# A change to a kernel

A Trainium2 kernel in raw Bass. Each change is traced through the code before it is run; then its result is given, and at the end why.

## The inputs

The reference program's inputs, by name, type and shape:

~~~text
L0_attn_x: float32 [4, 512, 128]
L0_attn_W_dq: float32 [64, 128]
L0_attn_W_uq: float32 [128, 64]
L0_attn_W_dkv: float32 [64, 128]
L0_attn_W_uk: float32 [128, 64]
L0_attn_W_uv: float32 [128, 64]
L0_attn_W_o: float32 [128, 128]
L0_ffn_router_w: float32 [128, 8]
L0_ffn_w0_kernel: float32 [8, 128, 688]
L0_ffn_w1_kernel: float32 [8, 128, 688]
L0_ffn_wo_kernel: float32 [8, 688, 128]
L1_attn_Wq: float32 [128, 128]
L1_attn_Wk: float32 [128, 128]
L1_attn_Wv: float32 [128, 128]
L1_attn_Wo: float32 [128, 128]
L1_attn_bo: float32 [128]
L1_ffn_Wr1: float32 [128, 32]
L1_ffn_br1: float32 [32]
L1_ffn_Wr2: float32 [32, 8]
L1_ffn_br2: float32 [8]
L1_ffn_Ws1: float32 [128, 512]
L1_ffn_bs1: float32 [512]
L1_ffn_Ws2: float32 [512, 128]
L1_ffn_bs2: float32 [128]
L1_ffn_We1: float32 [8, 128, 512]
L1_ffn_be1: float32 [8, 512]
L1_ffn_We2: float32 [8, 512, 128]
L1_ffn_be2: float32 [8, 128]
~~~

## The kernel

This version passes the check below. Parts that the changes do not touch are left out, as marked.

~~~python
from contextlib import ExitStack
import concourse.bass as bass
from concourse import mybir
F32 = mybir.dt.float32
F32R = mybir.dt.float32r
F16 = mybir.dt.float16
U32 = mybir.dt.uint32
I32 = mybir.dt.int32
BF16 = mybir.dt.bfloat16
ALU = mybir.AluOpType
ACT = mybir.ActivationFunctionType
AX = mybir.AxisListType.X
P = 128
BATCH, SEQ, C = 4, 512, 128
TOK = BATCH * SEQ
TILES = TOK // P
QT = SEQ // P
BLOCKS = TOK // 512
EPS = 1e-5
G, E = 8, 8
GTOK = TOK // G
CAP = (int(2.0 * GTOK / E) + 3) // 4 * 4
HID0 = 688
HCH = -(-HID0 // P)
# ... lines 25 to 29 left out
SLOTS = E * CAP
# ... lines 31 to 34 left out
SPLIT_AT = {c: [(slice(0, 2), slice(2 * HP * k, min(2 * HP * (k + 1), HAT[-1])))] for k, c in enumerate(SPLIT_STEPS)}
# ... lines 36 to 44 left out
TURN = [2, 4]
# ... lines 46 to 54 left out
STATIC = E
SLOTS1 = 256
SPARE = TOP * TOK // SLOTS1 - 1
# ... lines 58 to 62 left out
TILE_ORDER = [0, 1] + [v for n in range(6) for v in (STATIC + 2 * n, STATIC + 2 * n + 1, 2 + n)] + list(range(STATIC + 12, STATIC + SPARE))
# ... lines 64 to 72 left out
GROUPS1 = 8
# ... lines 74 to 77 left out
QUADS = NH // 4
UNITS = BATCH * QUADS
POWER_NORMS = tuple(range(2, 2 + BLOCKS)) + tuple(range(2 + BLOCKS, 2 + 2 * BLOCKS)) + (4 * BLOCKS + 2, 4 * BLOCKS + 3)
# ... lines 81 to 136 left out
    def step(self, ins):
        self.need(self.mark(ins))
# ... lines 139 to 150 left out
def program(nc, a, const, out):
    ctx = ExitStack()
    with ctx:
# ... lines 154 to 157 left out
        def over(name, under, skip, shape, dt):
            return nc.alloc_sbuf_tensor_at(name, shape, dt, offset=where[under] + skip)
# ... lines 160 to 175 left out
        X = sb("X", [P, TILES, C])
# ... lines 177 to 179 left out
        XTH = over("xt_high", "normed", 4 * TOK, [P, TOK], F32R)
# ... lines 181 to 199 left out
        at = [(2 * HW0 + HCH * C) * n for n in range(2)]
        w_f = [warena[:, o:o + 2 * HW0].rearrange("p (k h) -> p k h", k=2) for o in at]
        wo_s = [warena[:, o + 2 * HW0:o + 2 * HW0 + HCH * C].rearrange("p (c m) -> p c m", c=HCH) for o in at]
        wide = sb("wide", [P, TILES, SLOTS])
        wide_r = over("wide_r", "wide", 0, [P, TILES, SLOTS], F32R)
        cmb = sb("cmb", [P, 4, SLOTS])
        XNH = over("xn_high", "cmb", 0, [P, TILES, C], F32R)
        XNL = over("xn_low", "normed", 0, [P, TILES, C], F32R)
        XTL = over("xt_low", "cmb", 0, [P, TOK], F32R)
        wo_h = over("wo_high", "aarena", 4 * EARLY * HID1, [P, 2, HCH, C], F32R)
        w_h = over("w_high", "aarena", 4 * (EARLY * HID1 + 2 * HCH * C), [P, 2, HW0], F32R)
        ei = sb("ei", [P, E, G, CAP])
        eo = sb("eo", [P, G, E, CAP])
        ei_h = over("ei_high", "ei", 0, [P, E, G, CAP], F32R)
        w_l = [over(f"w_low{n}", "warena", 4 * o, [P, 2, HW0], F32R) for n, o in enumerate(at)]
        wo_l = [over(f"wo_low{n}", "warena", 4 * (o + 2 * HW0), [P, HCH, C], F32R) for n, o in enumerate(at)]
        hid0_f = normed[:, 0:RING0 * 512].rearrange("p (c s) -> p c s", c=RING0)
        hid0_l = over("hid0_low", "normed", 0, [P, RING0, 512], F32R)
        hid0_h = over("hid0_high", "normed", 4 * RING0 * 512, [P, RING0, 512], F32R)
# ... lines 219 to 227 left out
        u1l = over("u1_low", "u1", 0, [P, E1, HID1], F32R)
        d1l = over("d1_low", "d1", 0, [P, E1, ICH, C], F32R)
        ei_l = over("ei_low", "d1", 0, [P, E, G, CAP], F32R)
        u1h = over("u1_high", "aarena", 0, [P, E1, HID1], F32R)
        d1h = over("d1_high", "warena", 0, [P, E1, ICH, C], F32R)
        eo_f = eo[:, :, :, :].rearrange("p g e c -> p (g e c)")
        h1 = eo_f[0:RH + 1, 0:TOK]
        wide_f = wide[:, :, :].rearrange("p t s -> p (t s)")
        def wide_part(k, n):
            return wide_f[:, 1024 * k:1024 * k + n]
        hid_h = over("hid_high", "wide", 0, [P, RING, SLOTS1], F32R)
# ... lines 239 to 245 stand in the diff
        token16 = sb("token16", [P, TILES], F16)
        a16, b16 = [sb(n, [P, PAIRS1], F16) for n in ("a16", "b16")]
        y_t = over("y_turned", "ei", 0, [P, 2, ROWS1, C], F32)
        x_t = over("x_rows", "ei", 12288, [P, X_RING, ROWS1, C], F32)
        xh = over("x_high", "ei", 6144, [P, 3, SLOTS1], F32R)
        xl = over("x_low", "ei", 9216, [P, 3, SLOTS1], F32R)
        y_s = over("y_cols", "ei", 4096, [P, 2, SLOTS1], F32)
        spare_at = [("normed", 0), ("eo", 0), ("wide", 8 * RING * SLOTS1), ("eo", 8192)]
        spare_uh = [over(f"spare_uh{n}", u, o, [P, HID1], F32R) for n, (u, o) in enumerate(spare_at)]
        spare_ul = [over(f"spare_ul{n}", u, o + 2048, [P, HID1], F32R) for n, (u, o) in enumerate(spare_at)]
        spare_dh = [over(f"spare_dh{n}", u, o + 4096, [P, ICH, C], F32R) for n, (u, o) in enumerate(spare_at)]
        spare_dl = [over(f"spare_dl{n}", u, o + 6144, [P, ICH, C], F32R) for n, (u, o) in enumerate(spare_at)]
# ... lines 258 to 270 left out
        y_d = nc.dram_tensor("y_d", ((STATIC + SPARE) * SLOTS1, C), F32).ap()
        awk, at = {}, 0
        for n, rows, cols in (("dq", KVL, C), ("uq", C, KVL), ("dkv", KVL, C), ("uk", C, KVL), ("uv", C, KVL),
# ... lines 274 to 276 left out
            awk[n] = eo_f[0:rows, at:at + cols]
            at += cols
# ... lines 279 to 292 left out
        va = [eo_f[:, 512 * n:512 * n + 512].rearrange("p (t r v) -> p t r v", t=QT, r=4) for n in range(4)]
# ... lines 294 to 298 left out
        o_T = over("o_T", "nm", 0, [P, 4 * P], F32)
# ... lines 300 to 317 left out
        def experts_of(bank, at, n):
            return bank[:, at:at + n * E].rearrange("p (t e) -> p t e", e=E)
# ... lines 320 to 323 left out
        gates_p, key_p = [experts_of(B[5], n * TILES * E, TILES) for n in range(2)]
        m12_p = experts_of(B[5], 2 * TILES * E, PAIRS1)
        m1_p, m2_p = [experts_of(B[5], n * TILES * E, TILES) for n in (2, 3)]
        rest_p = experts_of(B[5], 3 * TILES * E, TILES)
        x_in, ident_in, const_in, aw_in, f0_in, f1_in, consts_up, zeros_up, x_out = [
            sem(n) for n in "x_in ident_in const_in aw_in f0_in f1_in consts_up zeros_up x_out".split()]
        vec_self, pool_self = sem("vec_self"), sem("pool_self")
        prep_ps, prep_sb = sem("prep_ps"), sem("prep_sb")
        ln = sems("ln", "var std xn xt_ps xt xl")
        split_h, split_l, d1_in = sem("split_h"), sem("split_l"), sem("d1_in")
        mx0 = sems("mx0", "xh xlo w_in0 w_in1 wo_in0 wo_in1 wh wl oh ol m1 p1 m1c p2 gates gt cmb el hh rest")
        F0 = ("logits shifted ex disp disp_ps up gelu hid down eo eot_ps eot ct_ps ct out x")
        F1 = ("xn_out ones_row h1_ps h1 logits shifted ex m ranked oh table idx spare dlt tanh up silu hi rest down "
              "sh xg0 xg1 xg2 xg3 xt xh xl ys turned taken y_out0 y_out1 sw0 sw1 sw2 sw3 yg0 yg1 yg2 yg3 got x")
        AT = ("v_ps v va a_full a_hi a_free mx_ps mx nm_hi nm nm_dma st exp masked pv os heads")
        MX = "qkv_ps qkv prod made sc_ps sub ex pv_free pv o o_out rows ot_ps ot out_ps x"
        PH = [sems("f0a", F0), sems("at0", AT), sems("f0b", F0),
              sems("f1", F1), sems("at1", MX)]
        PH.append(dict(PH[3]))
        for half, s in enumerate(PH):
            s["half"] = half
            s["split"] = {3: 0, 5: 1}.get(half)
            s["pass"] = {0: 0, 2: 1}.get(half)
            s["pass1"] = {3: 0, 5: 1}.get(half)
        PER1 = dict(xn_out=64, ones_row=1, h1_ps=4, h1=4, logits=1, shifted=1, ex=1, m=1, ranked=1, oh=PAIRS1 // OH_CHUNK, table=1, idx=1,
                    spare=1, dlt=1, tanh=1, up=ICH * UNITS1, silu=ICH * UNITS1, hi=TILES1,
                    rest=ICH * UNITS1, down=UNITS1, sh=UNITS1 - TILES1, xt=STATIC + SPARE, xh=STATIC + SPARE, xl=STATIC + SPARE,
                    ys=STATIC + SPARE, turned=UNITS1, taken=UNITS1,
                    y_out0=16 * -(-(STATIC + SPARE) // 2), y_out1=16 * ((STATIC + SPARE) // 2),
                    yg0=128, yg1=128, yg2=128, yg3=128, got=GROUPS1, x=BLOCKS)
        for r in range(X_RING):
            PER1[f"xg{r}"] = 16 * ROWS1 * len(range(r, STATIC + SPARE, X_RING))
        for r in range(SPARE_RING):
            PER1[f"sw{r}"] = 64 * len(range(r, SPARE, SPARE_RING))
        def n1(s, name, n):
            return n + s["pass1"] * PER1[name]
        def projected(n):
            return EARLY_QK[n % 2] if isinstance(n, int) and n < 6 else 6
        def maxima_bank(u, g):
            return B[EARLY_ROWS[g % 2]] if isinstance(u, int) and u == 0 else B[g % 2]
        block = ctx.enter_context(nc.Block())
        x_turned = B[4][:, 0:SLOTS1]
        def head_products(queries, slot, q0, q1):
# ... lines 367 to 384 left out
        def _(sp):
            sp.dma_start(IDENT, const[:, 0:P]).then_inc(ident_in, 16)
            xv = a["L0_attn_x"].rearrange("b (t p) c -> p (b t) c", p=P)
            for q in range(4):
                sp.dma_start(X[:, 4 * q:4 * q + 4, :], xv[:, 4 * q:4 * q + 4, :]).then_inc(x_in, 16)
# ... lines 390 to 430 left out
            def mixing(s):
                with sp.Fori(0, BATCH) as i:
                    for n in range(4):
                        sp.wait_ge(s["o"], 4 * i + n + 1)
                        sp.dma_start(heads_d[bass.ds(i, 1), :, P * n:P * n + P, :].rearrange("b h p d -> p (b h) d"),
                                     o_all[:, bass.ds(4 * i + n, 1), :].rearrange("p t (h d) -> p (t h) d", h=NH))\
                          .then_inc(s["o_out"], 16)
                    sp.wait_ge(s["o_out"], 64 * i + 64)
                    rows = heads_d[bass.ds(i, 1), :, :, :].rearrange("b h s d -> (b h s d)")
                    sp.dma_start(o_rows[:, bass.ds(4 * i, 4), :], rows.rearrange("(t p c) -> p t c", p=P, c=C))\
                      .then_inc(s["rows"], 16)
            def mixture1(s):
# ... lines 443 to 456 left out
                def y_rows(v):
                    sp.wait_ge(s["taken"], n1(s, "taken", v + 1))
                    rows = slice(SLOTS1 * TILE_ORDER[v], SLOTS1 * (TILE_ORDER[v] + 1))
                    sp.dma_start(y_d[rows, :].rearrange("(s p) c -> p s c", p=P), y_t[:, v % 2, :, :])\
# ... lines 461 to 468 left out
                for v in range(TILES1):
# ... lines 470 to 473 left out
                    y_rows(v)
# ... lines 475 to 485 left out
            mixing(PH[4])
            mixture1(PH[5])
            for q in range(4):
                sp.wait_ge(PH[5]["x"], n1(PH[5], "x", q + 1))
                sp.dma_start(out.rearrange("b (t p) c -> p (b t) c", p=P)[:, 4 * q:4 * q + 4, :],
                             X[:, 4 * q:4 * q + 4, :]).then_inc(x_out, 16)
            sp.wait_ge(x_out, 64)
        @block.gpsimd
        def _(pool):
# ... lines 495 to 501 left out
            def token_low(s):
                for q in range(BLOCKS):
                    pool.wait_ge(mx0["xh"], BLOCKS * s["pass"] + q + 1)
# ... lines 505 to 514 left out
            def low_parts(s):
                def pair(i, last=False):
                    for n in range(2):
                        e = E * s["pass"] + 2 * i + n
                        for k, (rows, c) in enumerate(((HP, slice(0, HCH - 1)), (HSZ[-1], slice(HCH - 1, HCH)))):
# ... lines 520 to 525 left out
                        if not (last and n == 1):
                            gate(4 * i + 2 * n + 2, 1 - n)
                            for piece, cols in enumerate(SPLIT_AT.values()):
# ... lines 529 to 546 left out
            def inverse_root(t0, t1, part):
                pool.wait_ge(ln["var"], part)
                pool.tensor_tensor(rstd[:, t0:t1], std[:, t0:t1], neg_half[:, t0:t1], ALU.pow).then_inc(ln["std"], 1)
            def early_roots():
                for q in range(BLOCKS):
                    inverse_root(4 * q, 4 * q + 4, POWER_NORMS[q])
            def values(s):
                def fill(b, j):
                    pool.tensor_copy(va[j][:, :, :, 0:HD],
                                     vtok[:, bass.ds(4 * b, 4), 4 * HD * j:4 * HD * (j + 1)]
                                     .rearrange("p t (r d) -> p t r d", r=4)).then_inc(s["va"], 1)
                pool.wait_ge(s["v"], 4)
                for j in range(4):
                    ins = pool.memset(va[j][:, :, :, :], 0.0)
                ch.step(ins)
                for j in range(4):
                    pool.memset(va[j][:, :, :, HD:HD + 1], 1.0)
                for j in range(4):
                    fill(0, j)
                zero = pool.to_reg(0.0)
                def mask(u, x0, x1):
                    for x in range(x0, x1):
                        kt, rp = x // 2, x % 2
                        block = pt[:, kt, 2 * rp:2 * rp + 2, P * kt:P * kt + P]
                        pool.wait_ge(s["exp"], 8 * u + x + 1)
                        pool.affine_select(block, block, [[0, 2], [1, P]], ALU.is_ge, zero, base=0, channel_multiplier=-1)\
                            .then_inc(s["masked"], 1)
                mask(0, 0, 8)
                for u in range(1, UNITS - 3):
                    mask(u, 0, 3)
# ... lines 577 to 590 stand in the diff
                    pool.tensor_tensor(*head_products(q_t[:, j, :], j, NH - POOL_HEADS, NH), ALU.mult).then_inc(s["prod"], 1)
                def weigh(u, j):
                    pool.wait_ge(s["ex"], u + 1)
                    if not (isinstance(u, int) and u < 2):
                        pool.wait_ge(s["pv_free"], u - 1)
                    p4 = pr_t[:, j, :, :].unsqueeze(2).to_broadcast([P, NH, HD, NH])
                    v4 = kvT_t[:, j, 1, :, :].unsqueeze(1).to_broadcast([P, NH, HD, NH])
                    pool.tensor_tensor(pvp[:, j % 2, :].rearrange("p (q d k) -> p q d k", q=NH, d=HD), p4, v4, ALU.mult)\
                        .then_inc(s["pv"], 1)
                def step(u, j, last=False):
                    if not last:
# ... lines 602 to 607 stand in the diff
                        step(4 * i + n, n)
                for n in range(4):
                    step(12 + n, n, last=(n == 3))
                weigh(15, 3)
                inverse_root(0, TILES - QT, POWER_NORMS[-2])
                inverse_root(TILES - QT, TILES, POWER_NORMS[-1])
            def bias_row(s):
                pool.memset(h1[RH:RH + 1, :], 1.0).then_inc(s["ones_row"], 1)
            def split_weights():
                for n in range(EARLY, SPLITS):
# ... lines 618 to 629 left out
            def mixture1(s):
                if s["pass1"] == 1:
                    pool.wait_ge(ln["std"], POWER_NORMS[-1])
                    pool.wait_ge(ln["xt"], BLOCKS * s["half"] + 1)
                    bias_row(s)
                pool.wait_ge(s["idx"], n1(s, "idx", 1))
                pool.wait_ge(s["xn_out"], n1(s, "xn_out", 16 * BLOCKS))
                for v in range(STATIC + SPARE):
                    if v >= X_RING:
                        pool.wait_ge(s["xt"], n1(s, "xt", v - X_RING + 1))
                    for k in range(ROWS1):
                        at = ROWS1 * TILE_ORDER[v] + k
                        pool.indirect_dma_start(x_t[:, v % X_RING, k, :], None, xn_d[:, :],
                                                bass.IndirectOffsetOnAxis(ap=idx_u[:, at:at + 1], axis=0))\
                            .then_inc(s[f"xg{v % X_RING}"], 16)
# ... lines 645 to 655 stand in the diff
            first_low(PH[0])
            low_parts(PH[0])
            early_roots()
            values(PH[1])
            token_low(PH[2])
            first_low(PH[2])
# ... lines 662 to 668 stand in the diff
            roots = 0
            def norm_std(t0, t1):
                nonlocal roots
                roots += 1
                while roots in POWER_NORMS:
                    roots += 1
                act.wait_ge(ln["var"], roots)
                act.activation(std[:, t0:t1], std[:, t0:t1], ACT.Sqrt).then_inc(ln["std"], 1)
            def plain_rows(s, q, bank):
                act.wait_ge(ln["xt_ps"], BLOCKS * s["half"] + q + 1)
                act.activation(XT[:, 512 * q:512 * q + 512], bank, ACT.Copy).then_inc(ln["xt"], 1)
# ... lines 680 to 695 left out
            def mixture0(s, first):
# ... lines 697 to 700 left out
                for q in range(BLOCKS):
                    act.wait_ge(ln["xn"], TILES * s["half"] + 4 * q + 4)
                    act.activation(XNH[:, 4 * q:4 * q + 4, :], XN[:, 4 * q:4 * q + 4, :], ACT.Copy).then_inc(mx0["xh"], 1)
# ... lines 704 to 762 left out
            def slots_turned(s, g):
                act.wait_ge(s["eot_ps"], g + 1)
                act.activation(ei[:, g, :, :].rearrange("p a b -> p (a b)"), B[g % 2], ACT.Copy)\
                   .then_inc(s["eot"], 1)
            def mixture1(s, f):
                def high_rows(q):
                    act.wait_ge(ln["xt_ps"], BLOCKS * s["half"] + q + 1)
                    act.activation(XTH[:, 512 * q:512 * q + 512], B[TURNED1[s["pass1"]][q]], ACT.Copy).then_inc(ln["xt"], 1)
# ... lines 771 to 824 left out
                def shared(w):
                    act.wait_ge(s["down"], n1(s, "down", w + 1))
                    act.wait_ge(s["turned"], n1(s, "turned", w - 1))
                    act.activation(y_s[:, w % 2, :], B[6 + w % 2][:, 0:SLOTS1], ACT.Identity, bias=be2c[:, E:E1])\
                       .then_inc(s["sh"], 1)
                def inputs(w):
                    act.wait_ge(s["xt"], n1(s, "xt", w + 1))
                    if w >= 3:
                        act.wait_ge(s["up"], n1(s, "up", ICH * (w - 2)))
                    act.activation(xh[:, w % 3, :], x_turned, ACT.Copy).then_inc(s["xh"], 1)
# ... lines 835 to 848 left out
            def attention(s, f, after):
# ... lines 850 to 865 left out
                def step(u, j, base, do, turned={}):
                    n = base
                    for x in range(8):
                        kt, rp = x // 2, x % 2
                        q0 = P * kt
                        act.wait_ge(s["st"], 8 * u + x + 1)
                        act.activation(pt[:, kt, 2 * rp:2 * rp + 2, q0:SEQ], pairs[1 + rp][:, :, q0:SEQ],
                                       ACT.Exp, scale=SCALE).then_inc(s["exp"], 1)
                        if x in turned:
                            plain_rows(after, turned[x], B[TURNED0[1][turned[x]]])
                        if x in (0, 4) and "a" in do:
                            hi(n, x // 4)
                            n += 1
                        if x == 1 and "o" in do:
                            act.wait_ge(s["pv"], u)
                            act.activation(osb, B[7], ACT.Copy).then_inc(s["os"], 1)
                        if x == 2 and "m" in do:
                            max_hi(n, u + 1, (j + 1) % 4)
                            n += 1
# ... lines 885 to 910 left out
                step(13, 1, 58, "mo")
                step(14, 2, 60, "mo", {4: 0, 6: 1})
                step(15, 3, 62, "o", {0: 2})
                act.wait_ge(s["pv"], UNITS)
                act.activation(osb, B[7], ACT.Copy).then_inc(s["os"], 1)
            def mixing(s):
# ... lines 917 to 928 left out
                def turned(b):
# ... lines 930 to 951 left out
                with act.Fori(0, BATCH - 2) as i:
                    for n in range(4):
                        evacuate(4 * i + n + 7, (n + 3) % 4)
                        if n == 2:
                            turned(i)
# ... lines 957 to 961 left out
                turned(BATCH - 2)
                turned(BATCH - 1)
# ... lines 964 to 968 left out
            mixing(PH[4])
            mixture1(PH[5], PH[4])
        @block.vector
        def _(dve):
# ... lines 973 to 985 left out
            def norm_stats(t0, t1):
                nonlocal parts
                for t in range(t0, t1):
                    ins = dve.bn_stats(stats[:, t, :], X[:, t, :])
# ... lines 990 to 995 left out
            def norm_apply(t0, t1, part):
                dve.wait_ge(ln["std"], part)
                if part not in POWER_NORMS:
                    ch.step(dve.reciprocal(rstd[:, t0:t1], std[:, t0:t1]))
                for t in range(t0, t1):
                    dve.tensor_scalar(XN[:, t, :], X[:, t, :], mv[:, t, 0:1], rstd[:, t:t + 1], ALU.subtract, ALU.mult)\
                       .then_inc(ln["xn"], 1)
            def low_rows(s, q):
                dve.wait_ge(ln["xt"], BLOCKS * s["half"] + q + 1)
                cols = slice(512 * q, 512 * q + 512)
                dve.tensor_tensor(XTL[:, cols], B[TURNED1[s["pass1"]][q]], XTH[:, cols].bitcast(F32), ALU.subtract)\
                   .then_inc(ln["xl"], 1)
# ... lines 1008 to 1027 left out
            def place_of(ps, one_hot, at):
                return dve.scalar_tensor_tensor(at[:, :, :], ps, 1.0, one_hot[:, :, :], ALU.add, ALU.mult)
            def mixture0(s, first):
# ... lines 1031 to 1070 left out
                def pair(i, first=False):
                    for n in range(2):
                        for c in range(HCH):
# ... lines 1074 to 1082 left out
                            if c in TURN:
                                at = 4 * i + 2 * n + TURN.index(c)
                                dve.wait_ge(s["ct_ps"], at + 1)
                                dve.tensor_copy(wide[:, bass.ds(at, 1), :].rearrange("p t s -> p (t s)"), B[5 + TURN.index(c)])\
# ... lines 1087 to 1091 left out
            def add_half(s, q, ps):
                dve.wait_ge(s["out"], q + 1)
                xq = X[:, 4 * q:4 * q + 4, :].rearrange("p t c -> p (t c)")
# ... lines 1095 to 1100 left out
            def places1(s):
# ... lines 1102 to 1113 left out
                for m, at in ((m1, m1_p), (m2, m2_p)):
                    ins = dve.tensor_tensor(at, slot, m[:, :, :], ALU.mult)
# ... lines 1116 to 1149 left out
            def products(s, u, j, heads):
# ... lines 1151 to 1153 left out
                dve.tensor_tensor(*head_products(B[2 + j % 2][:, 0:heads * HD], j, 0, heads), ALU.mult).then_inc(s["made"], 1)
# ... lines 1155 to 1180 left out
            def mixture1(s, f, after):
# ... lines 1182 to 1213 left out
                def expert_out(w):
                    dve.wait_ge(s["down"], n1(s, "down", w + 1))
                    if w >= 2:
                        dve.wait_ge(s["turned"], n1(s, "turned", w - 1))
                    if w == FIRST_SPARE:
                        dve.wait_ge(s["spare"], n1(s, "spare", 1))
                    dve.tensor_scalar(y_s[:, w % 2, :], B[6 + w % 2][:, 0:SLOTS1], bias(w), None, ALU.add).then_inc(s["ys"], 1)
                def take(w):
                    dve.wait_ge(s["turned"], n1(s, "turned", w + 1))
                    if w >= TILES1:
                        t = ROWS1 * (w - TILES1)
                        xq = X[:, t:t + ROWS1, :].rearrange("p t c -> p (t c)")
                        dve.scalar_tensor_tensor(xq, B[5][:, 0:SLOTS1], 0.5, xq, ALU.mult, ALU.add).then_inc(s["taken"], 1)
# ... lines 1227 to 1229 left out
                    dve.tensor_copy(y_t[:, w % 2, :, :].rearrange("p s c -> p (s c)"), B[5][:, 0:SLOTS1]).then_inc(s["taken"], 1)
                def inputs(w):
                    dve.wait_ge(s["xh"], n1(s, "xh", w + 1))
                    dve.tensor_tensor(xl[:, w % 3, :], x_turned, xh[:, w % 3, :].bitcast(F32), ALU.subtract).then_inc(s["xl"], 1)
                def lows(w, between):
                    for c in range(ICH):
                        if c == ICH - 1 and w < TILES1:
                            high(w)
                        low(w, c)
                        if c == 1 and between < TILES1:
                            inputs(between)
                def gathered(g):
                    dve.wait_ge(s["taken"], n1(s, "taken", TILES1 + g + 1))
                    dve.wait_ge(s[f"yg{g % 4}"], n1(s, f"yg{g % 4}", 64 * (g // 4 + 1)))
# ... lines 1244 to 1250 stand in the diff
                    ins.then_inc(s["got"], 1)
                dve.wait_ge(s["tanh"], n1(s, "tanh", 1))
                dve.tensor_scalar(w1t[:, :], e2t[:, :], 0.25, 0.25, ALU.mult, ALU.add)
                ch.step(dve.tensor_scalar(w2t[:, :], e2t[:, :], -0.25, 0.25, ALU.mult, ALU.add))
                inputs(0)
                lows(0, 1)
                inputs(2)
                for w in range(UNITS1):
                    if 0 < w <= TILES1:
                        expert_out(w - 1)
# ... lines 1261 to 1270 left out
                def complete(q):
                    dve.wait_ge(s["got"], n1(s, "got", 2 * q + 2))
# ... lines 1273 to 1279 left out
                if s["pass1"] == 1:
                    complete(0)
                    for g in range(3, GROUPS1):
# ... lines 1283 to 1306 left out
            def attention(s, f):
# ... lines 1308 to 1319 left out
                def maxima(u, j, g):
                    r, blocks = MAXIMA[g]
                    dve.wait_ge(s["mx_ps"], NMAX * u + g + 1)
                    at = 0
                    for qt in blocks:
                        n = P * (qt + 1)
                        part = maxima_bank(u, g)[:, at:at + n]
                        ins = dve.tensor_tensor_reduce(part, part, CAUSAL[:, SEQ - n:SEQ], 1.0, NEG, ALU.add, ALU.max,
                                                       mx[:, j % 2, qt, r:r + 1])
                        at += n
                    ins.then_inc(s["mx"], 1)
                def heads_out(n, u):
                    dve.wait_ge(s["a_full"], n + 1)
                    if not (isinstance(u, int) and u == 0):
                        dve.wait_ge(s["heads"], u)
# ... lines 1335 to 1338 left out
                def heads_add(n, u, b, j):
# ... lines 1340 to 1342 left out
                    xs = X[:, bass.ds(4 * b, 4), cols]
                    dve.tensor_tensor(xs, xs, o4, ALU.add).then_inc(s["heads"], 1)
                def step(u, b, j, base, do, stats_of={}, apply_to={}):
                    n = base
                    for x in range(8):
                        if "b" in do:
                            maxima(u + 2, (j + 2) % 4, MAX_FIRST[x])
                        if x == 7 and "o" in do:
                            heads_add(n - 1, u - 1, b if j else b - 1, (j + 3) % 4)
                        if x in (1, 5) and "a" in do:
                            split(n, u + 3, (j + 3) % 4, x // 4)
                            n += 1
                        if x == 3 and "m" in do:
                            max_lo(n, u + 1, (j + 1) % 4)
# ... lines 1357 to 1364 stand in the diff
                            apply(apply_to[x])
                        if x == 6 and "o" in do:
                            heads_out(n, u - 1)
                            n += 1
                        if "b" in do and x in MAX_SECOND:
                            maxima(u + 2, (j + 2) % 4, MAX_SECOND[x])
                dve.sem_inc(s["mx"], 1)
                def block(q):
                    add_half(f, q, B[OUT0[f["pass"]][q]])
                    norm_stats(4 * q, 4 * q + 4)
# ... lines 1375 to 1393 left out
                block(3)
                first_maxima(4, 6)
                apply(3)
                first_maxima(6, 8)
                split(4, 2, 2, 0)
                split(5, 2, 2, 1)
                first_maxima(8, NMAX)
                max_lo(6, 0, 0)
                for g in range(NMAX):
                    maxima(1, 1, g)
# ... lines 1404 to 1413 stand in the diff
                dve.wait_ge(s["heads"], UNITS)
                norm_stats(done, TILES)
                norm_apply(done, TILES, parts)
            def mixing(s, after):
                def step(u, j, score=True, exps=True, out=True):
                    summed = ch.n
                    if score:
                        products(s, u, j, NH - POOL_HEADS)
                    if exps:
                        dve.wait_ge(s["sc_ps"], u)
                        scores = B[4 + (j + 1) % 2][:, 0:NH * NH].rearrange("p (q k) -> p q k", q=NH)
                        last = (j + 3) % 4
                        top_of = ch.mark(dve.tensor_reduce(hmax[:, last, :], scores, AX, ALU.max))
                    ch.need(summed)
                    inverse = ch.mark(dve.reciprocal(hrec[:, (j + 2) % 4, :], hsum[:, (j + 2) % 4, :]))
                    if exps:
                        ch.need(top_of)
                        m3 = hmax[:, last, :].unsqueeze(2).to_broadcast([P, NH, NH])
                        dve.tensor_tensor(sc_t[:, last, :, :], scores, m3, ALU.subtract).then_inc(s["sub"], 1)
                    outputs(s, u - 2, (j + 2) % 4)
                    ch.need(inverse)
                    divide(s, u - 2, (j + 2) % 4)
                    if exps:
                        totals(s, u - 1, last)
                def add_out(b):
                    dve.wait_ge(s["out_ps"], b + 1)
                    xq = X[:, bass.ds(4 * b, 4), :].rearrange("p t c -> p (t c)")
                    dve.tensor_tensor(xq, B[7], xq, ALU.add).then_inc(s["x"], 1)
                dve.wait_ge(ln["xt"], BLOCKS * s["half"] + 2)
# ... lines 1443 to 1470 left out
            mixing(PH[4], PH[5])
            mixture1(PH[5], PH[4], None)
        @block.tensor
        def _(pe):
# ... lines 1475 to 1496 left out
            def norm(s):
                for t in range(TILES):
                    pe.wait_ge(ln["xn"], TILES * s["half"] + t + 1)
                    if t % 4 == 0 and t >= 8:
                        pe.wait_ge(ln["xt"], BLOCKS * s["half"] + t // 4 - 1)
                        if s["split"] is not None:
                            pe.wait_ge(ln["xl"], BLOCKS * s["split"] + t // 4 - 1)
# ... lines 1504 to 1508 left out
            def parts(out, wh, wl, xh, xl, start=True, stop=True):
                pe.matmul(out, wh, xh, start=start, stop=False)
                pe.matmul(out, wh, xl, start=False, stop=False)
                return pe.matmul(out, wl, xh, start=False, stop=stop)
            def block_logits(s, q):
                bank = B[LOGITS0[s["pass"]]]
                ready = max(q, 1) if s["pass"] else q
                pe.wait_ge(ln["xt"], BLOCKS * s["half"] + ready + 1)
# ... lines 1517 to 1519 left out
            def mixture0(s, first):
# ... lines 1521 to 1527 left out
                else:
                    busy(12, B[7])
                    pe.wait_ge(ln["xt"], BLOCKS * s["half"] + BLOCKS - 1)
                    turn_rows(s, BLOCKS - 1, B[TURNED0[1][BLOCKS - 1]])
                block_logits(s, BLOCKS - 1).then_inc(s["logits"], 1)
                if not first:
                    busy(8, B[7])
# ... lines 1535 to 1618 left out
            def combine(s, g):
# ... lines 1620 to 1622 left out
                for t in (2 * g, 2 * g + 1):
                    for ep in range(EP):
                        ins = pe.matmul(B[OUT0[s["pass"]][t // 4]][:, P * (t % 4):P * (t % 4) + P],
                                        wide[:, t, P * ep:P * ep + P],
                                        ei[:, g, :, :].rearrange("p a b -> p (a b)")[:, P * ep:P * ep + P],
# ... lines 1628 to 1635 left out
            def mixture1(s, f):
                def turn_block(q):
                    turn_rows(s, q, B[TURNED1[s["pass1"]][q]])
                def first_hidden(q):
                    pe.wait_ge(ln["xt"], BLOCKS * s["half"] + q + 1)
                    pe.wait_ge(ln["xl"], BLOCKS * s["split"] + q + 1)
# ... lines 1642 to 1670 left out
                else:
                    bias_product(f, BATCH - 1)
                    busy(12)
# ... lines 1674 to 1684 left out
                busy(6, B[2])
# ... lines 1686 to 1688 left out
                def inputs(w, c):
# ... lines 1690 to 1692 left out
                    if c == 0:
                        pe.wait_ge(s["xh"], n1(s, "xh", w + 1))
                        pe.wait_ge(s["xl"], n1(s, "xl", w + 1))
                    return xh[:, w % 3, :], xl[:, w % 3, :]
# ... lines 1697 to 1712 left out
                def y_ready(w):
                    if w < TILES1:
                        pe.wait_ge(s["ys"], n1(s, "ys", w + 1))
                    else:
                        pe.wait_ge(s["sh"], n1(s, "sh", w - TILES1 + 1))
# ... lines 1718 to 1733 left out
                def turn(w):
                    y_ready(w)
                    if w > 0:
                        pe.wait_ge(s["taken"], n1(s, "taken", w))
                    for k in range(ROWS1):
                        ins = pe.transpose(B[5][:, P * k:P * k + P], y_s[:, w % 2, P * k:P * k + P], IDENT)
                    ins.then_inc(s["turned"], 1)
                def turn_in(w):
# ... lines 1742 to 1745 left out
                    else:
                        pe.wait_ge(s["xl"], n1(s, "xl", w))
                    for k in range(ROWS1):
                        ins = pe.transpose(x_turned[:, P * k:P * k + P], x_t[:, r, k, :], IDENT)
                    ins.then_inc(s["xt"], 1)
                def rank():
                    pe.wait_ge(s["m"], n1(s, "m", 1))
                    pe.matmul(ranks, upper_b[:, :], m_b[:, :, :], start=True, stop=False, skip_group_check=True)
                    for t in range(TILES):
                        later = m_b[:, t, :].unsqueeze(1).to_broadcast([P, TILES - t, E])
                        ins = pe.matmul(ranks[:, t + 1:TILES + 1, :], ones_b[:, :], later, start=False, stop=(t == TILES - 1),
# ... lines 1757 to 1766 stand in the diff
                                    skip_group_check=True)
                ins.then_inc(s["table"], 1)
                busy(10)
                pe.wait_ge(split_l, SPLITS)
                turn_in(0)
                for c in range(ICH):
                    up(0, c)
                    if c % 2:
                        turn_in(1 + c // 2)
                for w in range(UNITS1):
# ... lines 1777 to 1785 left out
            def busy(n, bank=B[6]):
                for _ in range(n):
                    pe.matmul(bank, ident_b[:, :], ident_b[:, :].unsqueeze(1).to_broadcast([P, 4, P]), start=True, stop=True)
            def attention(s, f, after):
                def turn_block(q):
                    if q > 0:
                        pe.wait_ge(ln["xt"], BLOCKS * s["half"] + q)
# ... lines 1793 to 1812 left out
                def rows_scores(u, j, g):
# ... lines 1814 to 1816 left out
                    at = 0
                    for qt in blocks:
                        hi_k = P * (qt + 1)
                        ins = pe.matmul(bank[:, at:at + hi_k], qs[j][h, P * qt:P * qt + P],
                                        ks[j][h, 0:hi_k], start=True, stop=True, skip_group_check=True)
                        at += hi_k
# ... lines 1823 to 1842 left out
                def weigh(u, j, kt, q0, q1):
                    if kt == 0 and q0 == 0:
                        pe.wait_ge(s["va"], u + 1)
# ... lines 1846 to 1848 left out
                    for r in range(4):
                        ins = pe.matmul(B[7][32 * r:32 * r + 32, q0:q1], va[j][:, kt, r, :], pt[:, kt, r, q0:q1],
# ... lines 1851 to 1853 left out
                def step(u, b, j, base, do, turns={}, routed={}):
                    n = base
                    pe.wait_ge(s["a_free"], base)
                    pe.wait_ge(s["nm_dma"], 32 * (u + 1))
                    for x in range(8):
                        scores(u, j, x, (u + 2, (j + 2) % 4, MAX_FIRST[x]) if "b" in do else None)
                        if x == 0 and "a" in do:
                            project(n, b + 1 if j else b, (j + 3) % 4, 0)
                            n += 1
                        if x == 2 and "m" in do:
                            max_rows(n, u + 1, (j + 1) % 4)
                            n += 1
                        if x == 4 and "a" in do:
                            project(n, b + 1 if j else b, (j + 3) % 4, 1)
                            n += 1
                        if x == 6 and "o" in do:
                            heads_turn(n, u - 1)
                            n += 1
                        if "b" in do and x in MAX_SECOND:
                            rows(u + 2, (j + 2) % 4, MAX_SECOND[x])
                        if x < 2 and "o" in do:
                            weigh(u - 1, (j + 3) % 4, *WEIGH_LAST[x])
                        if x > 2:
                            weigh(u, j, *WEIGH[x - 3])
                        if x in turns:
                            if turns[x] == 2:
                                pe.wait_ge(ln["xt"], BLOCKS * after["half"] + 1)
                            turn_rows(after, turns[x], B[TURNED0[1][turns[x]]])
                        if x in routed:
                            block_logits(after, routed[x])
# ... lines 1884 to 1889 left out
                def values(q):
                    pe.wait_ge(ln["xt"], BLOCKS * s["half"] + q + 1)
# ... lines 1892 to 1903 left out
                pe.wait_ge(ln["xt"], BLOCKS * s["half"] + 1)
# ... lines 1905 to 1929 left out
                for g in range(0, NMAX, 2):
# ... lines 1931 to 1933 left out
                    busy(4)
                busy(8)
                pe.wait_ge(s["v"], 4)
                step(0, 0, 0, 7, "abm")
                with pe.Fori(0, 3) as i:
                    for n in range(4):
                        step(4 * i + 1 + n, i + (1 + n) // 4, (1 + n) % 4, 10 + 16 * i + 4 * n, "abmo")
                step(13, 3, 1, 58, "bmo")
                step(14, 3, 2, 60, "mo", turns={3: 0, 5: 1, 7: 2})
                step(15, 3, 3, 62, "o", routed={1: 0, 3: 1, 5: 2})
                for x in range(2):
                    weigh(UNITS - 1, 3, *WEIGH_LAST[x])
                heads_turn(63, UNITS - 1)
# ... lines 1947 to 1962 left out
            def mixing(s):
                def project(b):
                    bias_product(s, b)
                    rows_turn(s, b)
                    products(s, b)
                def queries(t):
                    pe.wait_ge(ln["xt"], BLOCKS * s["half"] + t // 4 + 1)
                    if t >= 2:
                        pe.wait_ge(s["qkv"], t - 1)
                        pe.wait_ge(s["made"], t - 1)
                    pe.matmul(B[2 + t % 2][:, 0:3 * C], xt_tile(t), wqkv[:, :], start=True, stop=True)\
                      .then_inc(s["qkv_ps"], 1)
                def scores(u):
                    if u >= 2:
                        pe.wait_ge(s["prod"], u - 1)
                    pe.wait_ge(s["made"], u + 1)
                    if u >= 2:
                        pe.wait_ge(s["sub"], u - 1)
                    p4 = prod[:, u % 2, :].rearrange("p (q d k) -> p q d k", q=NH, d=HD)
                    for d in range(HD):
                        ins = pe.matmul(B[4 + u % 2][:, 0:NH * NH], IDENT, p4[:, :, d, :], start=(d == 0), stop=(d == HD - 1))
                    ins.then_inc(s["sc_ps"], 1)
                turn_rows(s, 0, B[MIXED[0]])
                queries(0)
                queries(1)
                turn_rows(s, 1, B[MIXED[1]])
                for u in range(TILES):
                    if u + 2 < TILES:
                        queries(u + 2)
                    if u == 3:
                        pe.wait_ge(ln["xt"], BLOCKS * s["half"] + 3)
                        turn_rows(s, 3, B[MIXED[3]])
                    scores(u)
                    if u == 1:
                        turn_rows(s, 2, B[MIXED[2]])
                    if u in (7, 11):
                        if u == 7:
                            pe.wait_ge(ln["xt"], BLOCKS * s["half"] + BLOCKS)
                        project((u - 7) // 4)
                project(BATCH - 2)
# ... lines 2003 to 2006 left out
            mixing(PH[4])
# ... lines 2008 to 2029 left out
~~~

## The check

Each version is built for the chip and then run in the instruction-level simulator with its race detector on. The run must end, and the outputs must be finite and agree with the reference within bounds. A version can fail by a data race, a semaphore race, a deadlock, NaN or inf, wrong values, a read of memory that it has not written, or a refusal by the build. The simulator fills memory that was never written with NaN and refuses most reads of bytes that still belong to an earlier tile. The race detector takes semaphore waits and drains, with what follows from them, as order. Queue order serves between TensorE's matmuls and transposes, except in the row-tile case below; on another engine it does not order a compute instruction's write after an earlier compute instruction's read, whatever the distance. It also counts as data races, when nothing orders them, two engines on one PSUM bank and 32-partition quadrant, reads included; two matmuls from different row tiles of one tiling mode into one bank and quadrant; and two Pool instructions in which different Q7 cores both read or both write the same 16 partitions, the cores being counted from each operand's start partition. A wait on an engine's compute instruction covers its earlier compute instructions. Most reads of SBUF or PSUM bytes last written under another tensor's name are refused, padding included.

## Change 1, to the kernel above

~~~diff
--- before.py
+++ after.py
@@ -239,7 +239,7 @@
         hid_f = over("hid_full", "wide", 4 * RING * SLOTS1, [P, RING, SLOTS1], F32)
         hid_l = over("hid_low", "wide", 4 * RING * SLOTS1, [P, RING, SLOTS1], F32R)
         ei_f = ei[:, :, :, :].rearrange("p e g c -> p (e g c)")
-        yk = over("y_rows", "ei", 8192, [P, 4, 4, C], F32)
+        yk = [over(f"y_rows{n}", u, at, [P, 4, 4, C], F32) for n, (u, at) in enumerate((("ei", 8192), ("wide", 24576)))]
         oh_b = over("slot_in", "ei", 0, [P, PAIRS1 // OH_CHUNK, P, OH_CHUNK], F16)
         oh_a = over("slot_block", "ei", 8192, [P, PAIRS1 // OH_CHUNK, TABLE, OH_CHUNK], F16)
         cols16 = sb("cols16", [P, P, OH_CHUNK], F16)
@@ -577,14 +577,16 @@
                     pool.wait_ge(s["pv"], u)
                     fill((u - 1) // 4 + 1, (u - 1) % 4)
                     mask(u, 3, 8)
-                mask(UNITS - 3, 0, 3)
-                for q in range(BLOCKS - 1):
-                    mask(UNITS - 3, 3 + 2 * q, min(5 + 2 * q, 8))
-                    inverse_root(4 * q, 4 * q + 4, POWER_NORMS[BLOCKS + q])
-                mask(UNITS - 2, 0, 8)
+                    if u in (7, 11):
+                        q = u // 4 - 1
+                        inverse_root(4 * q, 4 * q + 4, POWER_NORMS[BLOCKS + q])
+                mask(UNITS - 3, 0, 8)
+                mask(UNITS - 2, 0, 3)
+                inverse_root(8, 12, POWER_NORMS[BLOCKS + 2])
+                mask(UNITS - 2, 3, 8)
                 mask(UNITS - 1, 0, 8)
                 inverse_root(TILES - QT, TILES, POWER_NORMS[2 * BLOCKS - 1])
-            def mixing(s):
+            def mixing(s, f):
                 def products(u, j):
                     pool.wait_ge(s["qkv"], u + 1)
                     pool.wait_ge(s["sc_ps"], u - 1)
@@ -602,6 +604,8 @@
                         products(u + 1, (j + 1) % 4)
                     weigh(u - 1, (j + 3) % 4)
                 for u in range(1, 4):
+                    if u == 2:
+                        pool.wait_ge(f["got"], n1(f, "got", GROUPS1))
                     step(u, u)
                 with pool.Fori(1, BATCH - 1) as i:
                     for n in range(4):
@@ -645,11 +649,9 @@
                 pool.wait_ge(s["y_out0"], n1(s, "y_out0", 16 * -(-(STATIC + SPARE) // 2)))
                 pool.wait_ge(s["y_out1"], n1(s, "y_out1", 16 * ((STATIC + SPARE) // 2)))
                 for g in range(GROUPS1):
-                    if g >= 4:
-                        pool.wait_ge(s["got"], n1(s, "got", g - 3))
                     for n in range(4):
                         col = TILES * (n % 2) + 2 * g + n // 2
-                        pool.indirect_dma_start(yk[:, g % 4, n, :], None, y_d[:, :],
+                        pool.indirect_dma_start(yk[g // 4][:, g % 4, n, :], None, y_d[:, :],
                                                 bass.IndirectOffsetOnAxis(ap=pos_u[:, col:col + 1], axis=0))\
                             .then_inc(s[f"yg{g % 4}"], 16)
             token_low(PH[0])
@@ -662,7 +664,7 @@
             low_parts(PH[2])
             split_weights()
             mixture1(PH[3])
-            mixing(PH[4])
+            mixing(PH[4], PH[3])
             mixture1(PH[5])
         @block.scalar
         def _(act):
@@ -1244,7 +1246,7 @@
                     for k, w in enumerate((w1t, w2t)):
                         for n in range(2):
                             t = 2 * g + n
-                            ins = dve.scalar_tensor_tensor(X[:, t, :], yk[:, g % 4, 2 * n + k, :], w[:, t:t + 1], X[:, t, :],
+                            ins = dve.scalar_tensor_tensor(X[:, t, :], yk[g // 4][:, g % 4, 2 * n + k, :], w[:, t:t + 1], X[:, t, :],
                                                            ALU.mult, ALU.add)
                         if k == 0:
                             ch.step(ins)
@@ -1357,8 +1359,7 @@
                             n += 1
                         if x in stats_of:
                             q = stats_of[x]
-                            if q == 0:
-                                dve.wait_ge(s["heads"], 12)
+                            dve.wait_ge(s["heads"], 4 * q + 4)
                             norm_stats(4 * q, 4 * q + 4)
                             block_part[q] = parts
                         if x in apply_to:
@@ -1404,10 +1405,12 @@
                 step(0, 0, 0, 7, "abm")
                 for i in range(3):
                     for n in range(4):
-                        step(4 * i + 1 + n, i + (1 + n) // 4, (1 + n) % 4, 10 + 16 * i + 4 * n, "abmo")
+                        step(4 * i + 1 + n, i + (1 + n) // 4, (1 + n) % 4, 10 + 16 * i + 4 * n, "abmo",
+                             stats_of={3: i - 1} if i and n == 1 else {})
                 done = TILES - QT
-                step(13, 3, 1, 58, "bmo", stats_of={1: 0, 3: 1, 5: 2})
-                step(14, 3, 2, 60, "mo", apply_to={0: 0, 1: 1, 2: 2})
+                step(13, 3, 1, 58, "bmo")
+                dve.wait_ge(s["va"], 16)
+                step(14, 3, 2, 60, "mo", stats_of={0: 2}, apply_to={1: 0, 2: 1, 4: 2})
                 step(15, 3, 3, 62, "o")
                 heads_out(63, UNITS - 1)
                 heads_add(63, UNITS - 1, 3, 3)
@@ -1757,10 +1760,9 @@
                                         skip_group_check=True)
                     ins.then_inc(s["ranked"], 1)
                 rank()
+                busy(10)
                 for n in range(PAIRS1):
                     if n % OH_CHUNK == 0:
-                        if n > 0:
-                            busy(4)
                         pe.wait_ge(s["oh"], n1(s, "oh", n // OH_CHUNK + 1))
                     chunk, k = n // OH_CHUNK, n % OH_CHUNK
                     ins = pe.matmul(table, oh_b[:, chunk, :, k], oh_a[:, chunk, :, k], start=(n == 0), stop=(n == PAIRS1 - 1),
~~~

### Trace

1. The diff, hunk by hunk.
- `yk` becomes two tensors: `y_rows0` at ei+8192 and `y_rows1` at wide+24576, each 4*4*128*4 = 8192 bytes.
- Pool attention: `inverse_root` for q = 0 and 1 moves to u = 7 and 11, and q = 2 moves into unit 14. It touches `std`, `rstd`, ln var and ln std.
- Pool `mixing` gains `f` and, at u == 2, a wait on `got` for GROUPS1. The call passes PH[3].
- Pool gathers lose the wait `pool.wait_ge(s["got"], n1(s, "got", g - 3))`; the destination becomes `yk[g // 4][:, g % 4, n, :]`, with semaphores still `yg{g % 4}`.
- The DVE reader `gathered` takes the new index.
- DVE attention: `stats_of` moves to units 6, 10 and 14 with a wait on `heads` of 4q+4; a wait on `va` of 16 is added; `apply_to` moves to x = 1, 2, 4.
- PE: `busy(10)` on B[6] goes after `rank()`, and the `busy(4)` calls between chunks go away.

2. Does `y_rows1` fit, and is it free? GTOK = 256, CAP = 64, SLOTS = 512, so `wide` has 16*512*4 = 32768 bytes, and 24576+8192 = 32768: it ends exactly at the end. `hid_h` and `hid_f` end at 2048*RING; the spare weights in `wide` follow, from 8*RING*256, for 8192 bytes. RING is left out, but those spare weights must fit in 32768, so RING is at most 12 and the hidden ring ends at or below 24576. Shared units that still run therefore do not touch the new tensor.

3. Could the spare weights still be read when a gather writes there? Pool first waits for all of `y_out0` and `y_out1`. A `y_rows` store follows `taken`, which follows `turned`, `ys` and `down` for that unit. By then no spare unit reads its weights. This closes for either value of RING.

4. Who overwrites `y_rows1` next? In mixing, `pvp[:, j % 2]` has 16*8*16*4 = 8192 bytes per half (UNITS = 16 gives QUADS = 4 and NH = 16). Where `pvp` and `prod` lie is left out. The new wait at u == 2 stands before `weigh(1)`, the first write of odd `pvp`, which agrees with an odd half at wide+24576. Does the wait close a cycle? `got` comes from the DVE's `gathered` of PH[3], which waits for `taken` and `yg`, none of which needs pool's mixing. The exact DVE order in pass 0 is left out; no printed line makes a cycle.

5. The removed wait. Old trip g = 4: pool waited for `got` of 1, which the DVE raises after reading group 0, itself after `yg0` of 64. So group 4's first DMA on `yg0` was issued only once group 0's four had fully counted. New trips, pass 0:
- g = 0: four indirect DMAs into yk[0][:, 0], each 16 on `yg0`, total 64.
- g = 1, 2, 3: the same on `yg1`, `yg2`, `yg3`.
- g = 4: four DMAs into yk[1][:, 0], each 16 on `yg0`, with no wait in between.
- g = 7: the same on `yg3`.
Up to eight DMAs on `yg0` are in flight together, reaching 128.

6. Which wait reads that count? The DVE has `dve.wait_ge(s[f"yg{g % 4}"], n1(s, f"yg{g % 4}", 64 * (g // 4 + 1)))`. For g = 0 this is 64; for g = 4 it is 128. Total counts match PER1 (128), so nothing hangs. Can 64 be reached without all of group 0? Each DMA's 16 arrives as separate increments from SDMA engines that finish independently. Suppose three of group 0's DMAs gave 48, the fourth gave 12, and a group 4 DMA gave 4: the count is 64 with group 0 incomplete. The DVE then reads yk[0][:, 0, n, :] while rows are still being written.

7. Does something else order the two groups? Both come from pool's queue, but the Trainium skill's DMA page says that a shared queue does not order completions, and that two DMAs in flight on one semaphore let a wait pass before the earlier has landed; it asks for one semaphore per in-flight slot. The other wait in `gathered`, `s["taken"]` of TILES1+g+1, concerns a shared unit on PE and DVE, not these DMAs. Before the loop, the `y_out` waits order the stores to DRAM and what those follow, not one gather group against another. No line stands between group 0's completion and group 4's issue. The fault holds for groups 1 to 3 against 5 to 7, and for PH[5] again with offset 128.

8. Across passes: does pass 1's first gather on `yg0` follow pass 0's last? Mixing's new wait on `got` of 8 lies between on pool's own stream, so yes. Only the overlap within a pass is open.

9. DVE stats. Trip i = 1, n = 1 is unit 6: `stats_of={3: 0}` with `heads` of 4. By x = 3 of unit 6, `heads_add` has run for units 0 to 4, so 5 ≥ 4. Trip i = 2 is unit 10: q = 1 needs 8, and units 0 to 8 give 9. Unit 14, x = 0: q = 2 needs 12, and units 0 to 12 give 13. Tiles 4q to 4q+3 belong to batch q, whose four units are then all added.

10. Pool's roots. At u = 7 pool waits for var of POWER_NORMS[4] = 6, raised in DVE's unit 6; at u = 11 for 7; in unit 14, after `mask(14, 0, 3)`, for 8. None of the DVE work before those stats needs pool's later masks. `apply_to` for q = 2 at x = 4 needs the root, which needs exps 0 to 2 of unit 14; PE turns q = 2 only at x = 7, and ACT takes q = 0 at x = 4 after PE's turn at x = 3. The chain runs forward. The wait on `va` of 16 needs 4 initial fills plus 12 for u = 1 to 12, reached before mask(13).

11. PE `busy(10)` on B[6]. The old calls came only after `oh` of 1, hence after the DVE had read `ranks`; the new one comes straight after `rank()`. If `ranks` or a live read lay in B[6], this would be a bank conflict. The bank of `ranks` is left out, so nothing is concluded.

12. Weighing. Step 6 stands on printed lines: one semaphore serves two groups in flight, and a wait of 64 can be met by either group's increments. It is a fault of order on every schedule, whichever DMA lands first. The read of yk[0] that it leaves unordered is its consequence; the wait itself is what the check meets as a semaphore race. Step 11 stays open as a lesser possibility of a PSUM conflict. The forecast is a failure by semaphore race on `yg0` to `yg3`.

Verdict before the run: it fails with a semaphore race (chance of passing: 15 in 100).

### Result

The version failed with a semaphore race.

~~~text
SemaphoreRace: DVE (I-6786) waits for semaphore $228 f1_yg0 >= 64, which can be met by Pool (I-2090) (incremented it to 16), Pool (I-2093) (incremented it to 32), Pool (I-2096) (incremented it to 48), Pool (I-2099) (incremented it to 64) and also by Pool (I-2138) (incremented it to 80), Pool (I-2141) (incremented it to 96), Pool (I-2144) (incremented it to 112), Pool (I-2147) (incremented it to 128): on hardware the wait may pass after either.
~~~

## Trying a fix

Steps 5 and 6 found this fault. The message's DVE wait of 64 on `f1_yg0` is `gathered(0)`; Pool I-2090 to I-2099 are group 0, I-2138 to I-2147 group 4. The repair must count both groups before either is read, while leaving Pool's eight gathers ungated.

~~~diff
--- before.py
+++ after.py
@@ -1243,5 +1243,5 @@
                 def gathered(g):
                     dve.wait_ge(s["taken"], n1(s, "taken", TILES1 + g + 1))
-                    dve.wait_ge(s[f"yg{g % 4}"], n1(s, f"yg{g % 4}", 64 * (g // 4 + 1)))
+                    dve.wait_ge(s[f"yg{g % 4}"], n1(s, f"yg{g % 4}", 128))
                     for k, w in enumerate((w1t, w2t)):
                         for n in range(2):
~~~

Each wait now counts all eight DMAs of its semaphore in that pass: 128, or 256 in pass 1. Pass 1's increments follow Pool's wait for all of pass 0's `got`. No cycle arises, since gathers 4 to 7 no longer need `got`; no semaphore or space is added. Group 0 is read only after group 4 lands. What could still show is a conflict of `busy(10)` on B[6], or a reuse of `wide` in a left-out line. Chance of passing: 85 in 100.

The patched version passed the check.

The pass confirms that a wait for all of a semaphore's increments in a pass cures the race, here without a run on a chip. It adds more order than needed: for g from 0 to 3, group g is read only after group g + 4 has landed too, so the DVE cannot read the earlier group of a pair while the later one is in flight. "The repair must count both groups before either is read" is too strong: a semaphore for each group would also do.

## Why change 1 failed

The deciding rule is in the message and in the Trainium skill's DMA page: two DMAs in flight on one semaphore let a wait pass early, and queue order does not order completions. Before the change, `pool.wait_ge(s["got"], n1(s, "got", g - 3))` held each later group back until the DVE had read the earlier one. By that page a chip could read rows not yet landed; no chip run is shown.

The trace in hindsight. The forecast was right. Step 6 decided it, and step 7 found no other order. The message confirms the pair on `yg0`; it does not name `yg1` to `yg3` or PH[5], where the same lines run.

Steps 2, 4 and 10 leaned partly on left-out lines (RING; the place of `pvp` and the DVE's order in pass 0; the rest of `norm_stats`). The doubt of step 11, the bank of `ranks` against `busy(10)`, was left open; the patched version keeps that call and passes, which closes it for the check. It also leaves the new `y_rows1` and the moved roots as they were.

To carry over. When a wait that throttles DMAs is removed because their buffers are now separate, check their completion semaphores too: groups in flight together need a semaphore each, or a wait that counts every group sharing one; otherwise the later group must be issued only after the earlier group's full count.
